# A change to a kernel

A Trainium2 kernel in Tile. Each change is traced through the code before it is run; then its result is given, and at the end why.

## The inputs

From the reference program:

~~~python
kernel_name = 'mk_flamingo_gated_d1_seqx_r4_439fe1'
~~~

The reference program's inputs, by name, type and shape:

~~~text
x: float32 [8, 256, 512]
ctx_2048: float32 [8, 256, 512]
g_xattn: float32 [1]
g_ffn: float32 [1]
L0_xattn_Wq: float32 [1024, 512]
L0_xattn_Wk: float32 [512, 128]
L0_xattn_Wv: float32 [512, 128]
L0_xattn_Wsk: float32 [512, 128]
L0_xattn_Wsv: float32 [512, 128]
L0_xattn_Wo: float32 [512, 512]
L0_ffn_w_router: float32 [512, 128]
L0_ffn_w_gate: float32 [512, 2048]
L0_ffn_w_up: float32 [512, 2048]
L0_ffn_w_down: float32 [256, 512]
L0_ffn_amplitudes: float32 [128, 8, 2]
L0_ffn_expert_scale: float32 [128]
L0_ffn_shared_w_gate: float32 [512, 512]
L0_ffn_shared_w_up: float32 [512, 512]
L0_ffn_shared_w_down: float32 [512, 512]
~~~

## The kernel

This version passes the check below. Parts that the changes do not touch are left out, as marked.

~~~python
from contextlib import ExitStack
from math import prod
import concourse.bass as bass
import concourse.tile as tile
from concourse import mybir
from concourse._compat import with_exitstack
from concourse.masks import make_identity
F32 = mybir.dt.float32
I32 = mybir.dt.int32
AF = mybir.ActivationFunctionType
ALU = mybir.AluOpType
AX = mybir.AxisListType
P = 128
B, T, HID = 8, 256, 512
NT = T // P
NC = HID // P
H, HK, D = 32, 8, 16
G = H // HK
NPAIR = HK // 2
Q = 32
NB = T // Q
NW = 3
WIN = 64
COLS = 2 * NW * Q
NK, I = 8, 256
E, TOPK = 128, 4
SI = 512
NSI = SI // P
LN_EPS, EPS = 1e-5, 1e-8
MASKED = 1e32
# ... lines 31 to 54 left out
):
    nc = tc.nc
    const = ctx.enter_context(tc.tile_pool(name="const", bufs=1))
    one = ctx.enter_context(tc.tile_pool(name="one", bufs=1))
    two = ctx.enter_context(tc.tile_pool(name="two", bufs=2))
    three = ctx.enter_context(tc.tile_pool(name="three", bufs=3))
    four = ctx.enter_context(tc.tile_pool(name="four", bufs=4))
    small = ctx.enter_context(tc.tile_pool(name="small", bufs=4))
    PS = bass.MemoryType.PSUM
    ps_sc = ctx.enter_context(tc.tile_pool(name="ps_sc", bufs=4, space=PS))
    ps_one = ctx.enter_context(tc.tile_pool(name="ps_one", bufs=1, space=PS))
    ps_gu = ctx.enter_context(tc.tile_pool(name="ps_gu", bufs=1, space=PS))
    sums = ctx.enter_context(
        tc.tile_pool(name="sums", bufs=1, space=bass.MemoryType.DRAM)
    )
    turns = [0]
    def next_bank(name):
        turns[0] += 1
        return ps_gu.tile([P, 2, T], F32, tag=f"gu{turns[0] % 3}", name=name)
    def other_bank(n, name):
        return ps_gu.tile([P, 2 * T], F32, tag=f"gu{n}", name=name)
# ... lines 76 to 78 left out
    GAP = 0.007
    def hold():
        me = object()
        queue.append(me)
        while queue[0] is not me or now[0] < given[0] + GAP:
            yield 0.4
    def give():
        queue.pop(0)
        given[0] = now[0]
    loaded = {}
    def load(b):
        xt = three.tile([P, NT, HID], F32, tag="x", name=f"x_{b}")
        nc.sync.dma_start(xt, x[b].rearrange("(t p) d -> p t d", p=P))
        return xt
    def load_context(b):
        ctT = one.tile([P, NC, T], F32, tag="shT" if b == 1 else "ctT", name=f"ctT_{b}")
        nc.sync.dma_start(ctT, context_t[b].rearrange("(c p) t -> p c t", p=P))
        return ctT
    def weight(src, rows, cols, name, eng):
        t = const.tile([P, rows // P, cols], F32, tag=name, name=name)
        eng.dma_start(t, src.rearrange("(c p) n -> p c n", p=P))
        return t
    x_0 = three.tile([P, NT, HID], F32, tag="x", name="x_0")
# ... lines 102 to 106 left out
    wq_sb = const.tile([P, 2 * NC, HID], F32, tag="wq", name="wq")
    for half, eng in enumerate((nc.scalar, nc.sync)):
# ... lines 109 to 117 left out
    ident = const.tile([P, P], F32, tag="ident", name="ident")
    make_identity(nc, ident)
    neghalf = const.tile([P, NT], F32, tag="neghalf", name="neghalf")
    nc.gpsimd.memset(neghalf, -0.5)
    def norm(xt, tiles, name):
        n = len(tiles)
        stats = small.tile([P, NT, 6], F32, tag="stats", name=f"st_{name}")
        mv = small.tile([P, NT, 2], F32, tag="mv", name=f"mv_{name}")
# ... lines 126 to 128 left out
        veps = small.tile([P, NT], F32, tag="veps", name=f"ve_{name}")
        nc.vector.tensor_scalar(veps[:, :n], mv[:, :n, 1], LN_EPS, None, op0=ALU.add)
        rstd = small.tile([P, NT], F32, tag="rstd", name=f"rs_{name}")
        nc.gpsimd.tensor_tensor(rstd[:, :n], veps[:, :n], neghalf[:, :n], ALU.pow)
        def normed():
            xns = []
            for j, t in enumerate(tiles):
                xn = two.tile([P, HID], F32, tag="xn", name=f"xn_{name}_{t}")
                nc.vector.tensor_scalar(
                    xn, xt[:, t, :], mv[:, j, 0:1], rstd[:, j : j + 1],
                    op0=ALU.subtract, op1=ALU.mult,
                )
                xns.append(xn)
            return xns
        return normed
    def transposed(dst, src, t, name, bank):
        pt = bank([P, NC, P], f"tr_{name}_{t}")
        for c in range(NC):
            nc.tensor.transpose(pt[:, c, :], src[:, c * P : (c + 1) * P], ident)
        return lambda: nc.scalar.copy(dst[:, :, t * P : (t + 1) * P], pt)
    first_normed = [norm(loaded[0][0], [t], f"a0_{t}")()[0] for t in range(NT)]
    rows_i = const.tile([P, 1], I32, tag="rows_i", name="rows_i")
    nc.gpsimd.iota(rows_i, pattern=[[0, 1]], base=0, channel_multiplier=1)
    odd_i = const.tile([P, 1], I32, tag="odd_i", name="odd_i")
# ... lines 153 to 155 left out
    kmask = const.tile([P, 2], F32, tag="kmask", name="kmask")
    nc.vector.tensor_copy(kmask[:, 1:2], odd_i)
    nc.vector.tensor_scalar(
        kmask[:, 0:1], kmask[:, 1:2], -1.0, 1.0, op0=ALU.mult, op1=ALU.add
    )
    dist = three.tile([P, NPAIR, COLS], F32, tag="pr", name="dist")[:, 0, : NW * Q]
    slope = const.tile([P, 1], F32, tag="slope", name="slope")
    for g in range(G):
        d = dist[g * Q : (g + 1) * Q, :]
        nc.gpsimd.iota(
            d, pattern=[[-1, NW * Q]], base=WIN, channel_multiplier=1,
            allow_small_or_imprecise_dtypes=True,
        )
        nc.gpsimd.affine_select(
# ... lines 170 to 177 left out
    nbias = const.tile([P, HK, NW * Q], F32, tag="nbias", name="nbias")
    for kv in range(HK):
        nc.gpsimd.tensor_scalar(
            nbias[:, kv], dist, slope, 2.0 ** (-8.0 * G * kv / H), op0=ALU.mult, op1=ALU.mult
        )
    vpad = const.tile([P, NT * 2, (2 * HK + 1) * D], F32, tag="vpad", name="vpad")
    nc.gpsimd.memset(vpad.rearrange("p a n -> p (a n)"), 0.0)
    vbd = const.tile([P, P // Q, NT * 2, HK, 2 * D], F32, tag="vbd", name="vbd")
    gates = const.tile([P, 2], F32, tag="gates", name="gates")
    tg = const.tile([P, 2], F32, tag="tg", name="tg")
    wo_sb = const.tile([P, 2, 2, HID], F32, tag="wo", name="wo")
    mix = const.tile([E, NK], F32, tag="mix", name="mix")
    later = {}
    def other_weights():
        nc.sync.dma_start(gates[:, 0:1], g_xattn.partition_broadcast(P))
        nc.sync.dma_start(gates[:, 1:2], g_ffn.partition_broadcast(P))
        wo_v = wo.rearrange("(c kg r) n -> c r kg n", c=4, kg=4)
        for c in range(4):
            nc.sync.dma_start(
                wo_sb[c * 32 : (c + 1) * 32].rearrange("r kh gp n -> r (kh gp) n"), wo_v[c]
            )
        amp = const.tile([E, NK, 2], F32, tag="amp", name="amp")
        nc.sync.dma_start(amp, amplitudes)
        escale = const.tile([E, 1], F32, tag="escale", name="escale")
        nc.sync.dma_start(escale, expert_scale.rearrange("(e o) -> e o", o=1))
        later["wr"] = weight(w_router, HID, E, "wr", nc.sync)
        return amp, escale
    def first_weights():
        for k in (2, 3, 0, 1):
            for g in range(1, 5):
                load_gu(k, g)
            if k == 2:
                yield 1.0
                later["wd"] = weight(w_down, I, HID, "wd", nc.sync)
                later["sd"] = weight(sw_down[SI // 2 :], SI // 2, HID, "sd", nc.sync)
            if k == 3:
                yield 2.0
                yield from first_sums(2)
                yield 1.0
                yield from first_sums(3)
        yield 3.0
        yield from first_sums(0)
        yield 1.0
        yield from first_sums(1)
    def first_sums(k):
        sub(k, 1, nc.gpsimd)
        yield 1.0
        sub(k, 3, nc.gpsimd)
        keep(k, 1)
        yield 1.0
        sub(k, 2)
        keep(k, 3)
        yield 1.0
        sub(k, 4)
        keep(k, 2)
        yield 1.0
        keep(k, 4)
        summed.add(k)
    def coefficients(amp, escale):
        nc.scalar.activation(tg, gates, AF.Tanh)
        psq = const.tile([E, NK, 2], F32, tag="psq", name="psq")
        nc.gpsimd.tensor_tensor(psq, amp, amp, ALU.mult)
        nc.gpsimd.tensor_tensor(mix, psq[:, :, 0], psq[:, :, 1], ALU.add)
        msum = const.tile([E, 1], F32, tag="msum", name="msum")
        nc.vector.tensor_reduce(msum, mix, AX.X, ALU.add)
        nc.vector.tensor_scalar(msum, msum, EPS, None, op0=ALU.add)
        mrec = const.tile([E, 1], F32, tag="mrec", name="mrec")
        nc.vector.reciprocal(mrec, msum)
        nc.vector.tensor_scalar(mix, mix, mrec, escale, op0=ALU.mult, op1=ALU.mult)
        nc.vector.tensor_scalar(mix, mix, 0.5, None, op0=ALU.mult)
    wgu = {}
    PIECES = NK + 2
    HALF = HID // 2
    scratch = {
        (k, g): sums.tile([P, 2, I], F32, tag=f"s{k}_{g}", name=f"s{k}_{g}")
        for k in range(NK)
        for g in range(1, 5)
    }
    summed = set()
    def load_gu(i, g):
        b, k = divmod(i, PIECES)
        if b >= B or (k >= NK and g > 2):
            return
        wgu[i, g] = ts = [
            two.tile([P, 2, I], F32, tag=f"w{g}{j}", name=f"w{g}{j}_{i}")
            for j in range(1 if g == 3 else 2)
        ]
        if k >= NK:
            for half in range(2):
                nc.sync.dma_start(ts[half], (sw_gate if g == 1 else sw_up)[k - NK, half])
            return
        if g != 3 or k not in summed:
            nc.sync.dma_start(ts[0], (w_gate, w_gate, w_up, w_up)[g - 1][k, int(g in (2, 4))])
        if k in summed:
            nc.sync.dma_start(ts[-1], scratch[k, g])
    def load_down(b, ic):
        wgu[b, "sd", ic] = t = two.tile([P, 2, I], F32, tag="w30", name=f"sd_{b}_{ic}")
        nc.sync.dma_start(t.rearrange("p c n -> p (c n)"), sw_down[ic * P : (ic + 1) * P, :])
    def after(i, g):
        b, k = divmod(i, PIECES)
        if g < 3:
            load_gu(i + 2, g)
        elif k < NK - 2:
            load_gu(i + 2, g)
        elif g == 3:
            load_down(b, k - (NK - 2))
        else:
            load_gu((b + 1) * PIECES + k - NK + 2, g)
    AFTER, BEFORE = 1.8, 0.8
    projected = {}
    ready = set()
    def project_first():
        xt, ctT = loaded[0]
        xnT = two.tile([P, NC, T], F32, tag="xo", name="xnT_0")
        kT = two.tile([P, 2, 2, T], F32, tag="kT", name="kT_0")
        qT = two.tile([P, NB, G, Q], F32, tag="qT", name="qT_0")
        tiles = [slice(t * P, (t + 1) * P) for t in range(NT)]
        def early(name, parts):
            bank = ps_sc.tile([P, 512], F32, tag="sc", name=name)
            return bank.rearrange("p (a n) -> p a n", a=parts)
        def keys(pk, s, cols):
            w_sb, src = ((wsk_sb, ctT), (wk_sb, xnT))[s]
            for c in range(NC):
                nc.tensor.matmul(
                    pk[:, s, cols], lhsT=w_sb[:, c, :], rhs=src[:, c, cols],
                    start=(c == 0), stop=(c == NC - 1),
                )
        def put_keys(pk, s, cols):
            for par in range(2):
                nc.scalar.activation(
                    kT[:, par, s, cols], pk[:, s, cols], AF.Copy, scale=kmask[:, par : par + 1]
                )
        def queries(pq, g, cols, cs):
            for c in cs:
                nc.tensor.matmul(
                    pq, lhsT=wq_sb[:, c, g * P : (g + 1) * P],
                    rhs=(ctT if c < NC else xnT)[:, c % NC, cols],
                    start=(c == 0), stop=(c == 2 * NC - 1),
                )
        def put_queries(pq, g, t):
            blocks = slice(t * NB // NT, (t + 1) * NB // NT)
            nc.scalar.activation(
                qT[:, blocks, g, :], pq.rearrange("p (b q) -> p b q", q=Q), AF.Copy, scale=-0.25
            )
        pk = early("pk_0", 2)
        keys(pk, 0, slice(0, T))
        pqs = [next_bank(f"pq_0_{g}")[:, 0, :P] for g in range(G - 1)]
        pqs.append(ps_one.tile([P, P], F32, tag="one", name="pq_0_3"))
        for g in range(G):
            queries(pqs[g], g, tiles[0], range(NC))
        put_keys(pk, 0, slice(0, T))
        transposed(xnT, first_normed[0], 0, "x0", lambda shape, name: early(name, NC))()
        keys(pk, 1, tiles[0])
# ... lines 331 to 337 left out
        evict = transposed(
            xnT, first_normed[1], 1, "x0",
            lambda shape, name: next_bank(name).rearrange("p t (a n) -> p (t a) n", n=P),
        )
        yield 0.5
        evict()
        pk = next_bank("pk_0_1")
        keys(pk, 1, tiles[1])
        yield 0.6
        put_keys(pk, 1, tiles[1])
        pv = next_bank("pv_0").rearrange("p t (s n) -> p t s n", s=2)
        for t in range(NT):
            for s, (w_sb, src) in enumerate(((wsv_sb, ctT), (wv_sb, xnT))):
# ... lines 351 to 364 left out
    def diagonals(qd, eng):
        for g in range(G):
            at = D * (1 - g % 2)
            eng.dma_start(
                vbd[g * Q : (g + 1) * Q, qd].rearrange("p a k r -> p a (k r)"),
                vpad[qd * Q : (qd + 1) * Q, :, at : at + 2 * HK * D],
            )
    def put_values(pv):
        nc.scalar.copy(
            vpad[:, :, D:].rearrange("p a (k r) -> p a k r", r=2 * D)[:, :, :, :D],
            pv.rearrange("p t s (k d) -> p (t s) k d", d=D),
        )
    def project(b):
        def own():
            yield from hold()
        def bank(shape, name):
            return ps_one.tile(shape, F32, tag="one", name=name)
# ... lines 382 to 392 left out
        xnT = two.tile([P, NC, T], F32, tag="xo", name=f"xnT_{b}")
# ... lines 394 to 400 left out
        kT = two.tile([P, 2, 2, T], F32, tag="kT", name=f"kT_{b}")
        yield from own()
        pk = bank([P, 2, T], f"pk_{b}")
        for s, (w_sb, src) in enumerate(((wsk_sb, ctT), (wk_sb, xnT))):
# ... lines 405 to 417 left out
        qT = two.tile([P, NB, G, Q], F32, tag="qT", name=f"qT_{b}")
# ... lines 419 to 448 left out
    def attention(b):
# ... lines 450 to 452 left out
        oT = two.tile([P, 2, 2, T], F32, tag="xo", name=f"oT_{b}")
# ... lines 454 to 459 left out
        def seen(row, qb):
            return row.rearrange("p (s k) -> p s k", s=2)[:, :, max(0, NW - 1 - qb) * Q :]
        taken = [0]
        def bank(name):
            taken[0] += 1
            if b == 0 and taken[0] > 4 * NPAIR and taken[0] % 6 < 2:
                return other_bank(taken[0] % 6, name)
            return ps_sc.tile([P, 2 * COLS + P], F32, tag="sc", name=name)
# ... lines 468 to 497 left out
        def exponentials():
            for part, nmax, den in exps:
                nc.scalar.activation(
                    part, part, AF.Exp, bias=nmax, scale=-1.0, accum_out=den
                )
            exps.clear()
        exps = []
        def divide(i, j, pr, den):
            rden = small.tile([P, NPAIR], F32, tag="rden", name=f"rd_{b}_{i}_{j}")
            nc.vector.reciprocal(rden, den)
            for p in range(NPAIR):
                part = seen(pr[:, p, :], groups[i][1] + j)
                nc.gpsimd.tensor_scalar(
                    part, part, rden[:, p : p + 1], 1.0, op0=ALU.mult, op1=ALU.mult
                )
        def turn(u, pr, pt):
            qb = groups[u // 2][1] + u % 2
            lo = max(0, NW - 1 - qb) * Q
            nc.vector.transpose(
                pt[:, u % 4].rearrange("p c (s k) -> p (c s) k", s=2)[:, :, lo:],
                pr.rearrange("p c (s k) -> p (c s) k", s=2)[:, :, lo:],
            )
        def values(m, s, pt, scs):
            par, qb0 = groups[2 * m]
            kbs = range(max(0, qb0 - NW + 1), qb0 + P // Q)
            for kb in kbs:
                lo, hi = max(kb, qb0) - qb0, min(kb + NW - qb0, P // Q)
                for c in range(NPAIR):
                    for gp in range(2):
# ... lines 527 to 532 left out
                        )
                        nc.tensor.matmul(
                            scs[gp][
                                32 * c : 32 * (c + 1), 2 * COLS + lo * Q : 2 * COLS + hi * Q
# ... lines 537 to 540 left out
                            rhs=moving,
                            start=(kb == kbs[0] and s == 0),
                            stop=(kb == kbs[-1] and s == 1),
                            skip_group_check=True,
                        )
        def take(m, scs):
            par, qb0 = groups[2 * m]
            for gp in range(2):
                nc.scalar.copy(
                    oT[:, gp, par, qb0 * Q : qb0 * Q + P], scs[gp][:, 2 * COLS :]
                )
        n = len(groups)
        prs, dens, pts = {}, {}, {}
        for u in range(2 * n + 4):
            i, j = divmod(u, 2)
            m = i // 2 - 1 if i >= 3 and i % 2 else None
            if j == 0:
                if i < n:
                    scs = score(i)
                elif m is not None:
                    scs = [bank(f"sc_{b}_{i}_{p}") for p in range(2)]
            if m is not None:
                values(m, j, pts[m], scs)
            exponentials()
            if i < n:
                prs[u] = three.tile([P, NPAIR, COLS], F32, tag="pr", name=f"pr_{b}_{u}")
                nmax = small.tile([P, NPAIR], F32, tag="nmax", name=f"nm_{b}_{u}")
                dens[u] = small.tile([P, NPAIR], F32, tag="den", name=f"dn_{b}_{u}")
            yield 1.0
            for step, ps in enumerate(((2,), (3,), (0, 1))):
                if b > 0 and u in (1, 2) and step < 2:
                    diagonals(2 * (u - 1) + step, nc.sync)
                exponentials()
                for p in ps:
                    if i < n:
                        soften(i, j, p, scs, prs[u], nmax, dens[u])
                if step == (0 if b > 0 else 1) and 0 <= u - 1 < 2 * n:
                    divide((u - 1) // 2, (u - 1) % 2, prs[u - 1], dens.pop(u - 1))
                if step == (1 if b > 0 else 2) and 0 <= u - 2 < 2 * n:
                    k = (u - 2) // 4
                    if (u - 2) % 4 == 0:
                        pts[k] = two.tile(
                            [P, P // Q, NPAIR, COLS], F32, tag="pt", name=f"pt_{b}_{k}"
                        )
                    turn(u - 2, prs.pop(u - 2), pts[k])
                if step == 1 and j == 1 and m is not None:
                    take(m, scs)
                    if m == n // 4 - 1:
                        start(tail(b, 0, oT), 0.30 if b > 0 else 0.22, total=37.0)
                if u < 2 * n + 2:
                    yield 1.0 if i < n else 0.8
        start(tail(b, 1, oT), 0.31 if b > 0 else 0.16, total=37.0)
        yield 0.1
    hTs, coef, turned = {}, {}, set()
    sides = {}
    def token_sums(b, hT):
        sT = one.tile([P, NC, T], F32, tag="sT", name=f"sT_{b}").rearrange(
            "p s (c n) -> p s c n", n=P
        )
        a11, a12 = hT[:, : NC // 2, :P], hT[:, NC // 2 :, :P]
        a21, a22 = hT[:, : NC // 2, P:], hT[:, NC // 2 :, P:]
        nc.vector.tensor_add(sT[:, 0], a21, a22)
        nc.vector.tensor_sub(sT[:, 1], sT[:, 0], a11)
        nc.vector.tensor_sub(sT[:, 2], a11, a21)
        nc.vector.tensor_sub(sT[:, 3], a12, sT[:, 1])
        return sT
    def tail(b, t, oT):
        mine = []
        def take_bank():
            mine.append(b > 0 or "fed" in ready)
            if mine[-1]:
                yield from hold()
        def give_bank():
            if mine[-1]:
                give()
        def bank(shape, name):
            if mine[-1]:
                return ps_one.tile(shape, F32, tag="one", name=name)
            flat = other_bank(2 - 2 * t, name)[:, : prod(shape[1:])]
            return flat.rearrange("p (a n) -> p a n", a=shape[1]) if len(shape) == 3 else flat
        n = f"{b}_{t}"
        xt, _ = loaded[b]
        yield 2.0
        while t > 0 and (b, t - 1) not in turned:
            yield 0.4
        yield from take_bank()
        po = bank([P, HID], f"po_{n}")
        for ch in range(4):
            nc.tensor.matmul(
                po, lhsT=oT[:, ch // 2, ch % 2, t * P : (t + 1) * P],
                rhs=wo_sb[:, ch % 2, ch // 2, :], start=(ch == 0), stop=(ch == 3),
            )
        yield 4.5
        nc.vector.scalar_tensor_tensor(
            out=xt[:, t, :], in0=po, scalar=tg[:, 0:1], in1=xt[:, t, :],
            op0=ALU.mult, op1=ALU.add,
        )
        give_bank()
# ... lines 639 to 642 left out
        if t == 0:
            hTs[b] = two.tile([P, NC, T], F32, tag="hT", name=f"hT_{b}")
        hT = hTs[b]
        yield from take_bank()
        evict = transposed(hT, xn, t, f"f{b}", bank)
        yield 2.5
        evict()
        give_bank()
        yield 2.5
        turned.add((b, t))
        if t == NT - 1:
            sides[b] = token_sums(b, hT)
        yield from take_bank()
        pl = bank([P, E], f"pl_{n}")
        for c in range(NC):
            nc.tensor.matmul(
                pl, lhsT=hT[:, c, t * P : (t + 1) * P], rhs=later["wr"][:, c, :],
                start=(c == 0), stop=(c == NC - 1),
            )
        yield 3.5
        nmax = small.tile([P, 1], F32, tag="rnm", name=f"rnm_{n}")
        nc.vector.tensor_reduce(nmax, pl, AX.X, ALU.max, negate=True)
        prob = one.tile([P, E + 4], F32, tag="prob", name=f"prob_{n}")
        nc.gpsimd.memset(prob[:, E:], -1.0)
        den = small.tile([P, 1], F32, tag="rdn", name=f"rdn_{n}")
# ... lines 668 to 670 left out
        rden = small.tile([P, 1], F32, tag="rrd", name=f"rrd_{n}")
        nc.vector.reciprocal(rden, den)
        nc.vector.tensor_scalar(prob[:, :E], prob[:, :E], rden, None, op0=ALU.mult)
        top = small.tile([P, 8], F32, tag="top", name=f"top_{n}")
        nc.vector.max(out=top, in_=prob[:, :E])
        tsum = small.tile([P, 1], F32, tag="tsum", name=f"tsum_{n}")
        nc.vector.tensor_reduce(tsum, top[:, :TOPK], AX.X, ALU.add)
        nc.vector.memset(top[:, TOPK:], -1.0)
        rest = one.tile([P, E + 4], F32, tag="rest", name=f"rest_{n}")
        nc.vector.match_replace(out=rest, in_to_replace=top, in_values=prob, imm_value=0.0)
        sel = rest[:, :E]
        nc.vector.tensor_sub(sel, prob[:, :E], sel)
        nc.vector.tensor_scalar(tsum, tsum, EPS, None, op0=ALU.add)
        rts = small.tile([P, 1], F32, tag="rts", name=f"rts_{n}")
        nc.vector.reciprocal(rts, tsum)
        yield 4.0
        yield from take_bank()
        pst = bank([P, P], f"pst_{n}")
        nc.tensor.transpose(pst, sel, ident)
        yield 2.5
        selT = one.tile([P, P], F32, tag="selT", name=f"selT_{n}")
        nc.scalar.copy(selT, pst)
        give_bank()
        yield 1.5
        yield from take_bank()
        pc = bank([P, NK], f"pc_{n}")
        nc.tensor.matmul(pc, lhsT=selT, rhs=mix, start=True, stop=True)
        yield 2.5
        cf = small.tile([P, NK], F32, tag="cf", name=f"cf_{n}")
        nc.vector.tensor_scalar(cf, pc, rts, None, op0=ALU.mult)
        give_bank()
        coef[b, t] = cf
        yield 0.0
    def sub(k, which, eng=None):
        (b11, t1), (b21, t2), (b12,), (b22, t4) = (wgu[k, g] for g in range(1, 5))
        out, one, other = {
            1: (t1, b12, b11), 2: (t2, b22, t1), 3: (b12, b22, b12), 4: (t4, b21, t2)
        }[which]
        (eng or (nc.vector if which in (1, 3) else nc.gpsimd)).tensor_sub(out, one, other)
    def keep(k, *groups):
        for g in groups:
            nc.sync.dma_start(scratch[k, g], wgu[k, g][-1])
    stored = set()
    def tanh(gate, name):
        th = four.tile([P, I], F32, tag="th", name=name)
        nc.scalar.activation(th, gate, AF.Tanh, scale=0.5)
        return th
    def silu2(th, gate):
        nc.vector.scalar_tensor_tensor(
            out=th, in0=th, scalar=1.0, in1=gate, op0=ALU.add, op1=ALU.mult
        )
    def feed_forward(b):
        while b > 0 and b - 1 not in stored:
            yield 0.2
        while b not in sides:
            yield 0.2
        ready.add("fed")
        hT = hTs[b]
        xt, _ = loaded[b]
        mixed = [one.tile([P, I], F32, tag=f"mixed{t}", name=f"mixed_{b}_{t}") for t in range(NT)]
        ths = {}
        sT = sides.pop(b)
        lower, upper = range(NC // 2), range(NC // 2, NC)
        sides_of = {
            1: [hT[:, c, :P] for c in lower],
            2: [hT[:, c, :P] for c in upper],
            3: [sT[:, 3, c, :] for c in lower],
            4: [hT[:, c, P:] for c in upper],
            5: [sT[:, 0, c, :] for c in lower],
            6: [sT[:, 1, c, :] for c in lower],
            7: [sT[:, 2, c, :] for c in lower],
        }
        weights_of = {1: (1, 0), 5: (1, 1), 2: (2, 0), 6: (2, 1), 7: (3, 0), 3: (4, 0), 4: (4, 1)}
        def block(k, m, dst, first=False):
            g, j = weights_of[m]
            w = wgu[b * PIECES + k, g][j]
            for c in range(NC // 2):
                nc.tensor.matmul(
                    dst, lhsT=sides_of[m][c], rhs=w[:, c, :],
                    start=(first and c == 0), stop=(c == NC // 2 - 1), skip_group_check=True,
                )
        odd, even, tiles = {}, {}, {}
        def tmp(pool, tag, k):
            t = tiles[tag, k] = pool.tile([P, I], F32, tag=tag, name=f"{tag}_{b}_{k}")
            return t
        def one_and_five(k):
            odd[k] = next_bank(f"m15_{b}_{k}")
            block(k, 1, odd[k][:, 0, :], first=True)
            block(k, 5, odd[k][:, 1, :])
            after(b * PIECES + k, 1)
        def keep_one_and_five(k):
            nc.scalar.copy(tmp(two, "u", k), odd[k][:, 0, :])
            nc.scalar.copy(tmp(two, "m5", k), odd[k][:, 1, :])
        def seven_and_six(k):
            even[k] = next_bank(f"m76_{b}_{k}")
            block(k, 7, even[k][:, 0, :], first=True)
            block(k, 6, even[k][:, 1, :])
            after(b * PIECES + k, 3)
        def keep_seven(k):
            u, m7 = tiles["u", k], tmp(two, "m7", k)
            nc.scalar.copy(m7, even[k][:, 0, :])
            yield 0.6
            nc.vector.tensor_add(u, u, even[k][:, 1, :])
            nc.gpsimd.tensor_add(m7, m7, u)
            nc.gpsimd.tensor_add(m7, m7, tiles.pop(("m5", k)))
        def two_and_three(k):
            block(k, 2, odd[k][:, 0, :])
            block(k, 3, odd[k][:, 1, :])
            after(b * PIECES + k, 2)
        def first_tile(k):
            bank = odd.pop(k)
            nc.vector.tensor_add(tmp(one, "up0", k), tiles["u", k], bank[:, 1, :])
            th = tanh(bank[:, 0, :], f"th_{b}_0_{k}")
            yield 0.6
            silu2(th, bank[:, 0, :])
            ths[k, 0] = th
        def four(k):
            block(k, 4, even[k][:, 0, :])
            after(b * PIECES + k, 4)
        def second_gate(k):
            gate = tmp(one, "gate1", k)
            nc.vector.tensor_add(gate, tiles.pop(("u", k)), even.pop(k)[:, 0, :])
            yield 0.5
            th = tanh(gate, f"th_{b}_1_{k}")
            yield 0.6
            silu2(th, gate)
            ths[k, 1] = th
        def mix_product(k, t):
            th, up = ths.pop((k, t)), tiles.pop(("m7" if t else "up0", k))
            nc.vector.scalar_tensor_tensor(
                out=th if k else mixed[t], in0=th, scalar=coef[b, t][:, k : k + 1], in1=up,
                op0=ALU.mult, op1=ALU.mult,
            )
            if k:
                nc.gpsimd.tensor_add(mixed[t], mixed[t], th)
        for k in range(NK):
            late = b == 0 and k > 3
            more = b == 0 and 3 < k + 1 < NK
            one_and_five(k)
            if late:
                keep(k, 3)
            if k:
                yield from first_tile(k - 1)
            yield 1.13 if k else 1.73
            if k:
                four(k - 1)
            keep_one_and_five(k)
            if k:
                mix_product(k - 1, 0)
                yield 0.86
            if late:
                keep(k, 2)
            seven_and_six(k)
            if k:
                yield from second_gate(k - 1)
            if more:
                sub(k + 1, 1)
            yield 0.63 if k else 1.73
            if late:
                keep(k, 4)
                summed.add(k)
            two_and_three(k)
            if k:
                mix_product(k - 1, 1)
            yield from keep_seven(k)
            if more:
                sub(k + 1, 3)
                sub(k + 1, 2)
                sub(k + 1, 4)
            yield 1.13
            if more:
                keep(k + 1, 1)
        i = b * PIECES + NK
        shT = one.tile([P, NSI, T], F32, tag="shT", name=f"shT_{b}")
        def act(ic, pg):
            th = tanh(pg[:, 0, :], f"sth_{b}_{ic}")
            yield 0.7
            silu2(th, pg[:, 0, :])
            nc.vector.scalar_tensor_tensor(
                out=shT[:, ic, :], in0=th, scalar=0.5, in1=pg[:, 1, :],
                op0=ALU.mult, op1=ALU.mult,
            )
        last = None
        for ic in range(NSI):
            pg = next_bank(f"ps_{b}_{ic}")
            for j in range(2):
                w = wgu[i + ic // 2, j + 1]
                for c in range(NC):
                    nc.tensor.matmul(
                        pg[:, j, :], lhsT=w[c // 2][:, c % 2, ic % 2 * P : (ic % 2 + 1) * P],
                        rhs=hT[:, c, :], start=(c == 0), stop=(c == NC - 1),
                    )
                if ic == 0:
                    if j == 0:
                        yield from first_tile(NK - 1)
                        yield 1.13
                        four(NK - 1)
                        mix_product(NK - 1, 0)
                        yield 0.86
                    else:
                        yield from second_gate(NK - 1)
                        yield 0.63
            if ic % 2:
                for g in range(1, 3):
                    after(i + ic // 2, g)
            cost = 3.46 if ic > 0 else 0.0
            if last is not None:
                yield from act(*last)
                cost -= 0.7
            last = ic, pg
            if ic == 1:
                mix_product(NK - 1, 1)
            yield cost
            if ic == 2:
                pm = next_bank(f"pm_{b}").rearrange("p t (j n) -> p t j n", j=2)
                for t in range(NT):
                    for j in range(2):
                        nc.tensor.transpose(
                            pm[:, t, j, :], mixed[t][:, j * P : (j + 1) * P], ident
                        )
        mT = one.tile([P, NT, 2, P], F32, tag="mT", name=f"mT_{b}")
        nc.scalar.copy(mT, pm)
        late = act(*last)
        down = [wgu[b, "sd", ic].rearrange("p c n -> p (c n)") for ic in range(NSI // 2)]
        down += [later["sd"][:, ic, :] for ic in range(NSI // 2)]
        pds = []
        for t in range(NT):
            po = next_bank(f"pd_{b}_{t}").rearrange("p a n -> p (a n)")
            pds.append(po)
            for ic in range(NSI // 2):
                nc.tensor.matmul(
                    po, lhsT=shT[:, ic, t * P : (t + 1) * P], rhs=down[ic],
                    start=(ic == 0), stop=False,
                )
        for k in range(2):
            load_gu((b + 1) * PIECES + k, 3)
        cost = 3.46
        for step in late:
            yield step
            cost -= step
        yield cost
        for t, po in enumerate(pds):
            inner = [(mT[:, t, j, :], later["wd"][:, j, :]) for j in range(2)]
            inner += [
                (shT[:, ic, t * P : (t + 1) * P], down[ic]) for ic in range(NSI // 2, NSI)
            ]
            for j, (lhsT, rhs) in enumerate(inner):
                nc.tensor.matmul(po, lhsT=lhsT, rhs=rhs, start=False, stop=(j == len(inner) - 1))
            yield 3.46
            nc.vector.scalar_tensor_tensor(
                out=xt[:, t, :], in0=po, scalar=tg[:, 1:2], in1=xt[:, t, :],
                op0=ALU.mult, op1=ALU.add,
            )
            nc.sync.dma_start(out[b, t * P : (t + 1) * P, :], xt[:, t, :])
        stored.add(b)
    EARLY, FIRST = -0.2, -0.04
    active = []
    def start(gen, length, at=None, total=8.0):
        active.append([now[0] if at is None else at, gen, length / total])
    def once(what, *args):
        what(*args)
        yield 0.0
    def run(until):
        while active:
            item = min(active, key=lambda a: a[0])
            if item[0] >= until:
                return
            now[0] = item[0]
            cost = next(item[1], None)
            if cost is None:
                active.remove(item)
            else:
                item[0] += cost * item[2]
    with tc.manual_schedule():
        first = project_first()
        next(first)
        coef_in = other_weights()
        start(attention(0), 0.42, at=-0.62, total=74.1)
        start(first, 0.12, at=-0.615, total=7.1)
        start(project(1), 0.54, at=-0.54, total=44.0)
        start(first_weights(), 0.42, at=-0.52, total=25.0)
        start(once(coefficients, *coef_in), 1.0, at=-0.46)
        at = -0.2
        while 0 not in sides:
            at += 0.005
            run(at)
        for b in range(B):
            if b > 0:
                run(b + EARLY)
                if b + 1 < B:
                    start(attention(b + 1), 0.86, at=b + EARLY, total=74.1)
                run(float(b))
                at = float(b)
            else:
                start(attention(1), 0.74, at=max(at, FIRST), total=74.1)
            start(feed_forward(b), b + 1.0 - at, at=at, total=73.2)
            if b + 2 < B:
                start(project(b + 2), 0.62, at=b + (0.01 if b > 0 else -0.06), total=60.0)
        run(float(B + 1))
_INS = [
    "x", "ctx_2048", "g_xattn", "g_ffn",
    "L0_xattn_Wq", "L0_xattn_Wk", "L0_xattn_Wv", "L0_xattn_Wsk", "L0_xattn_Wsv", "L0_xattn_Wo",
# ... lines 973 to 976 left out
def kernel(**inputs):
    import numpy as np
    import concourse.bacc as bacc
    from concourse.bass_utils import run_bass_kernel_spmd
    nc = bacc.Bacc("TRN2", target_bir_lowering=False, num_devices=1)
    arrays, args = {}, []
    for name in _INS:
# ... lines 984 to 986 left out
        if name == "ctx_2048":
            a = a.transpose(0, 2, 1)
        if name.endswith(("w_gate", "w_up")):
            a = a.reshape(2, 2, P, -1, I).transpose(3, 0, 2, 1, 4)
        a = np.ascontiguousarray(a)
        arrays[f"in_{name}"] = a
        args.append(
            nc.dram_tensor(f"in_{name}", a.shape, mybir.dt.from_np(a.dtype), kind="ExternalInput").ap()
        )
    args.append(nc.dram_tensor("out_0", (B, T, HID), F32, kind="ExternalOutput").ap())
    with tile.TileContext(nc) as tc:
        gated_block(tc, *args)
    r = run_bass_kernel_spmd(nc, [arrays], core_ids=[0])
    return r.results[0]["out_0"]
~~~

## The check

Each version is built for the chip and then run in the instruction-level simulator with its race detector on. The run must end, and the outputs must be finite and agree with the reference within bounds. A version can fail by a data race, a semaphore race, a deadlock, NaN or inf, wrong values, a read of memory that it has not written, or a refusal by the build. The simulator fills memory that was never written with NaN and refuses most reads of bytes that still belong to an earlier tile. Tile gives a tile its slot at its first write; tiles of one tag take their slots in the order in which the code first writes them, while other ready work may be reordered; a deadlock over slots is found when the kernel is built. The race detector takes semaphore waits and drains, with what follows from them, as order. Queue order serves between TensorE's matmuls and transposes, except in the row-tile case below; on another engine it does not order a compute instruction's write after an earlier compute instruction's read, whatever the distance. It also counts as data races, when nothing orders them, two engines on one PSUM bank and 32-partition quadrant, reads included; two matmuls from different row tiles of one tiling mode into one bank and quadrant; and two Pool instructions in which different Q7 cores both read or both write the same 16 partitions, the cores being counted from each operand's start partition. A wait on an engine's compute instruction covers its earlier compute instructions. Most reads of SBUF or PSUM bytes last written under another tensor's name are refused, padding included.

## Change 1, to the kernel above

~~~diff
--- before.py
+++ after.py
@@ -209,7 +209,10 @@
             if k == 2:
                 yield 1.0
                 later["wd"] = weight(w_down, I, HID, "wd", nc.sync)
-                later["sd"] = weight(sw_down[SI // 2 :], SI // 2, HID, "sd", nc.sync)
+                later["sd"] = sd = const.tile([P, NSI // 2, HID], F32, tag="sd", name="sd")
+                nc.sync.dma_start(
+                    sd, sw_down.rearrange("(j o p) n -> o p j n", o=2, p=P)[1]
+                )
             if k == 3:
                 yield 2.0
                 yield from first_sums(2)
@@ -250,24 +253,22 @@
     HALF = HID // 2
     scratch = {
         (k, g): sums.tile([P, 2, I], F32, tag=f"s{k}_{g}", name=f"s{k}_{g}")
-        for k in range(NK)
+        for k in range(PIECES)
         for g in range(1, 5)
     }
     summed = set()
     def load_gu(i, g):
         b, k = divmod(i, PIECES)
-        if b >= B or (k >= NK and g > 2):
+        if b >= B:
             return
         wgu[i, g] = ts = [
             two.tile([P, 2, I], F32, tag=f"w{g}{j}", name=f"w{g}{j}_{i}")
             for j in range(1 if g == 3 else 2)
         ]
-        if k >= NK:
-            for half in range(2):
-                nc.sync.dma_start(ts[half], (sw_gate if g == 1 else sw_up)[k - NK, half])
-            return
         if g != 3 or k not in summed:
-            nc.sync.dma_start(ts[0], (w_gate, w_gate, w_up, w_up)[g - 1][k, int(g in (2, 4))])
+            of_bases, of_shared = ((w_gate, sw_gate), (w_up, sw_up))[(g - 1) // 2]
+            src = of_bases[k] if k < NK else of_shared[k - NK]
+            nc.sync.dma_start(ts[0], src[int(g in (2, 4))])
         if k in summed:
             nc.sync.dma_start(ts[-1], scratch[k, g])
     def load_down(b, ic):
@@ -275,14 +276,10 @@
         nc.sync.dma_start(t.rearrange("p c n -> p (c n)"), sw_down[ic * P : (ic + 1) * P, :])
     def after(i, g):
         b, k = divmod(i, PIECES)
-        if g < 3:
+        if g == 3 and k >= NK:
+            load_down(b, 2 * (k - NK))
+        else:
             load_gu(i + 2, g)
-        elif k < NK - 2:
-            load_gu(i + 2, g)
-        elif g == 3:
-            load_down(b, k - (NK - 2))
-        else:
-            load_gu((b + 1) * PIECES + k - NK + 2, g)
     AFTER, BEFORE = 1.8, 0.8
     projected = {}
     ready = set()
@@ -744,11 +741,21 @@
         def block(k, m, dst, first=False):
             g, j = weights_of[m]
             w = wgu[b * PIECES + k, g][j]
-            for c in range(NC // 2):
-                nc.tensor.matmul(
-                    dst, lhsT=sides_of[m][c], rhs=w[:, c, :],
-                    start=(first and c == 0), stop=(c == NC // 2 - 1), skip_group_check=True,
-                )
+            if k < NK:
+                for c in range(NC // 2):
+                    nc.tensor.matmul(
+                        dst, lhsT=sides_of[m][c], rhs=w[:, c, :],
+                        start=(first and c == 0), stop=(c == NC // 2 - 1), skip_group_check=True,
+                    )
+                return
+            for ic in range(2):
+                cols = slice(ic * P, (ic + 1) * P)
+                for c in range(NC // 2):
+                    nc.tensor.matmul(
+                        dst[:, cols], lhsT=w[:, c, cols], rhs=sides_of[m][c],
+                        start=(first and ic == c == 0), stop=(c == NC // 2 - 1),
+                        skip_group_check=True,
+                    )
         odd, even, tiles = {}, {}, {}
         def tmp(pool, tag, k):
             t = tiles[tag, k] = pool.tile([P, I], F32, tag=tag, name=f"{tag}_{b}_{k}")
@@ -797,15 +804,24 @@
             ths[k, 1] = th
         def mix_product(k, t):
             th, up = ths.pop((k, t)), tiles.pop(("m7" if t else "up0", k))
+            if k >= NK:
+                nc.vector.scalar_tensor_tensor(
+                    out=shT[:, 2 * (k - NK) : 2 * (k - NK) + 2, t * P : (t + 1) * P],
+                    in0=th.rearrange("p (c n) -> p c n", n=P), scalar=0.5,
+                    in1=up.rearrange("p (c n) -> p c n", n=P), op0=ALU.mult, op1=ALU.mult,
+                )
+                return
             nc.vector.scalar_tensor_tensor(
                 out=th if k else mixed[t], in0=th, scalar=coef[b, t][:, k : k + 1], in1=up,
                 op0=ALU.mult, op1=ALU.mult,
             )
             if k:
                 nc.gpsimd.tensor_add(mixed[t], mixed[t], th)
-        for k in range(NK):
+        for k in range(PIECES):
             late = b == 0 and k > 3
-            more = b == 0 and 3 < k + 1 < NK
+            more = b == 0 and 3 < k + 1 < PIECES
+            if k == NK:
+                shT = one.tile([P, NSI, T], F32, tag="shT", name=f"shT_{b}")
             one_and_five(k)
             if late:
                 keep(k, 3)
@@ -840,88 +856,60 @@
             yield 1.13
             if more:
                 keep(k + 1, 1)
-        i = b * PIECES + NK
-        shT = one.tile([P, NSI, T], F32, tag="shT", name=f"shT_{b}")
-        def act(ic, pg):
-            th = tanh(pg[:, 0, :], f"sth_{b}_{ic}")
-            yield 0.7
-            silu2(th, pg[:, 0, :])
-            nc.vector.scalar_tensor_tensor(
-                out=shT[:, ic, :], in0=th, scalar=0.5, in1=pg[:, 1, :],
-                op0=ALU.mult, op1=ALU.mult,
-            )
-        last = None
-        for ic in range(NSI):
-            pg = next_bank(f"ps_{b}_{ic}")
-            for j in range(2):
-                w = wgu[i + ic // 2, j + 1]
-                for c in range(NC):
-                    nc.tensor.matmul(
-                        pg[:, j, :], lhsT=w[c // 2][:, c % 2, ic % 2 * P : (ic % 2 + 1) * P],
-                        rhs=hT[:, c, :], start=(c == 0), stop=(c == NC - 1),
-                    )
-                if ic == 0:
-                    if j == 0:
-                        yield from first_tile(NK - 1)
-                        yield 1.13
-                        four(NK - 1)
-                        mix_product(NK - 1, 0)
-                        yield 0.86
-                    else:
-                        yield from second_gate(NK - 1)
-                        yield 0.63
-            if ic % 2:
-                for g in range(1, 3):
-                    after(i + ic // 2, g)
-            cost = 3.46 if ic > 0 else 0.0
-            if last is not None:
-                yield from act(*last)
-                cost -= 0.7
-            last = ic, pg
-            if ic == 1:
-                mix_product(NK - 1, 1)
-            yield cost
-            if ic == 2:
-                pm = next_bank(f"pm_{b}").rearrange("p t (j n) -> p t j n", j=2)
-                for t in range(NT):
-                    for j in range(2):
-                        nc.tensor.transpose(
-                            pm[:, t, j, :], mixed[t][:, j * P : (j + 1) * P], ident
-                        )
-        mT = one.tile([P, NT, 2, P], F32, tag="mT", name=f"mT_{b}")
-        nc.scalar.copy(mT, pm)
-        late = act(*last)
-        down = [wgu[b, "sd", ic].rearrange("p c n -> p (c n)") for ic in range(NSI // 2)]
-        down += [later["sd"][:, ic, :] for ic in range(NSI // 2)]
-        pds = []
-        for t in range(NT):
-            po = next_bank(f"pd_{b}_{t}").rearrange("p a n -> p (a n)")
-            pds.append(po)
-            for ic in range(NSI // 2):
-                nc.tensor.matmul(
-                    po, lhsT=shT[:, ic, t * P : (t + 1) * P], rhs=down[ic],
-                    start=(ic == 0), stop=False,
-                )
-        for k in range(2):
-            load_gu((b + 1) * PIECES + k, 3)
-        cost = 3.46
-        for step in late:
-            yield step
-            cost -= step
-        yield cost
-        for t, po in enumerate(pds):
-            inner = [(mT[:, t, j, :], later["wd"][:, j, :]) for j in range(2)]
-            inner += [
-                (shT[:, ic, t * P : (t + 1) * P], down[ic]) for ic in range(NSI // 2, NSI)
-            ]
-            for j, (lhsT, rhs) in enumerate(inner):
-                nc.tensor.matmul(po, lhsT=lhsT, rhs=rhs, start=False, stop=(j == len(inner) - 1))
-            yield 3.46
+        down = [
+            wgu[b, "sd", ic].rearrange("p c n -> p (c n)") if ic % 2 == 0
+            else later["sd"][:, ic // 2, :]
+            for ic in range(NSI)
+        ]
+        last = PIECES - 1
+        def shared(po, t, ic, **flags):
+            nc.tensor.matmul(po, lhsT=shT[:, ic, t * P : (t + 1) * P], rhs=down[ic], **flags)
+        def mixture(po, t, j):
+            nc.tensor.matmul(
+                po, lhsT=mT[:, t, j, :], rhs=later["wd"][:, j, :], start=False, stop=False
+            )
+        def put(po, t):
             nc.vector.scalar_tensor_tensor(
                 out=xt[:, t, :], in0=po, scalar=tg[:, 1:2], in1=xt[:, t, :],
                 op0=ALU.mult, op1=ALU.add,
             )
             nc.sync.dma_start(out[b, t * P : (t + 1) * P, :], xt[:, t, :])
+        po0 = next_bank(f"pd_{b}_0").rearrange("p a n -> p (a n)")
+        for ic in range(2):
+            shared(po0, 0, ic, start=(ic == 0), stop=False)
+        yield from first_tile(last)
+        yield 1.13
+        four(last)
+        mix_product(last, 0)
+        yield 0.86
+        pm = next_bank(f"pm_{b}").rearrange("p t (j n) -> p t j n", j=2)
+        for t in range(NT):
+            for j in range(2):
+                nc.tensor.transpose(pm[:, t, j, :], mixed[t][:, j * P : (j + 1) * P], ident)
+        yield from second_gate(last)
+        mT = one.tile([P, NT, 2, P], F32, tag="mT", name=f"mT_{b}")
+        nc.scalar.copy(mT, pm)
+        shared(po0, 0, 3, start=False, stop=False)
+        yield 0.86
+        mix_product(last, 1)
+        for j in range(2):
+            mixture(po0, 0, j)
+        yield 1.73
+        shared(po0, 0, 2, start=False, stop=True)
+        po1 = next_bank(f"pd_{b}_1").rearrange("p a n -> p (a n)")
+        shared(po1, 1, 0, start=True, stop=False)
+        load_gu((b + 1) * PIECES, 3)
+        shared(po1, 1, 1, start=False, stop=False)
+        yield 2.6
+        put(po0, 0)
+        for j in range(2):
+            mixture(po1, 1, j)
+        yield 1.73
+        shared(po1, 1, 2, start=False, stop=False)
+        load_gu((b + 1) * PIECES + 1, 3)
+        shared(po1, 1, 3, start=False, stop=True)
+        yield 2.5
+        put(po1, 1)
         stored.add(b)
     EARLY, FIRST = -0.2, -0.04
     active = []
@@ -963,7 +951,7 @@
                 at = float(b)
             else:
                 start(attention(1), 0.74, at=max(at, FIRST), total=74.1)
-            start(feed_forward(b), b + 1.0 - at, at=at, total=73.2)
+            start(feed_forward(b), b + 1.0 - at, at=at, total=71.7)
             if b + 2 < B:
                 start(project(b + 2), 0.62, at=b + (0.01 if b > 0 else -0.06), total=60.0)
         run(float(B + 1))
~~~

### Trace

1. The diff, in order.
- `first_weights`: `later["sd"]`, tag "sd", [128, 2, 512], now takes `sw_down` rows with o = 1.
- `scratch`: keys for k = 8, 9 are added in DRAM.
- `load_gu`: g = 3, 4 and the sums now also serve k = 8, 9.
- `after`: g = 3 with k >= 8 loads `sd` 0 or 2 (tag "w30"); everything else loads i + 2.
- `block`: for k >= 8 the weight is `lhsT` and the output is [units, tokens].
- `mix_product`: for k >= 8 it writes `shT`. The loop runs over 10 pieces, and `shT` is created at k = 8.
- The tail of `feed_forward` is rewritten: banks po0, pm, po1, and late loads into "w30".
- `total` goes from 73.2 to 71.7.

2. Weight indices. `((w_gate, sw_gate), (w_up, sw_up))[(g - 1) // 2]` gives gate for g = 1, 2 and up for g = 3, 4, with half `int(g in (2, 4))`. g = 1..4 are therefore b11, b21, b12, b22, as `sub` unpacks them. The removed code took `sw_gate[k - NK, half]` with the same layout. Indices agree.

3. Down rows. `"(j o p) n -> o p j n"`[1] holds row 256j + 128 + p, which is chunk 1 for j = 0 and chunk 3 for j = 1. `load_down(b, 2 * (k - NK))` gives chunks 0 and 2. `down[ic]` picks even chunks from wgu and odd ones from `later`. All four match.

4. Are the sums for k = 8, 9 ready before use? In batch 0, `more` holds for k + 1 = 4..9, so `sub(8, ..)` runs at k = 7 and `sub(9, ..)` at k = 8, on tiles loaded two trips earlier. `keep(9, 1)` is emitted at k = 8, `keep(9, 3)` before `after(9, 3)`, `keep(9, 2)` before `after(9, 2)`, and `keep(9, 4)` before `four(9)`. Every read precedes the load that replaces the tile. In batch 1, `k in summed` holds and `scratch` was written.

5. PSUM bits for the transposed block. For m = 1, ic = 0, c = 0 has start, which clears the bank's bits. ic = 0, c = 1 adds; ic = 1, c = 0 meets clear bits and overwrites. m = 5 overwrites the other half, and m = 2, 3 add. The Trainium skill's PSUM page states exactly this: `first_mm` clears bits over the bank, and later writes overwrite where clear. Each operand is [128, 128] into `dst[:, cols]`. Values hold.

6. Banks. Counting odd8 as 0: even8 = 1, odd9 = 2, even9 = 0, po0 = 1, pm = 2, po1 = 0. odd8 is last read in `first_tile(8)` before even9; even8 in `second_gate(8)` before po0; odd9 in `first_tile(9)` before pm; even9 in `second_gate(9)` before po1. Next batch: po0 and pm are read before bank 1 and bank 2 return. The order holds.

7. Tag "w30", two slots: w3_8, w3_9, sd0, sd2, then w3_10, w3_11. sd0 is last read by `shared(po1, 1, 0)`, directly before `load_gu((b + 1) * PIECES, 3)`. sd2 is last read by `shared(po1, 1, 2)`, before the other load. No inversion here.

8. Output sums. po0 receives ic 0, 1, 3, both mixtures, then 2 with stop. po1 receives 0, 1, both mixtures, 2, 3. `shT` for t = 0, chunks 0-1 comes from `mix_product(8, 0)` on trip 9; chunks 2-3 from `mix_product(9, 0)`, before `shared(po0, 0, 3)`. `mixed` is complete after `mix_product(7, 1)` on trip 8, before pm. Complete.

9. Which single-slot tiles now live longer? `shT_0` shares a slot with `ctT_1`, whose readers in `project(1)` end near time 0, long before trip 9. `sT` comes from `one`, bufs = 1, and `sides_of` 3, 5, 6, 7 read it. Its last reader was block 3 of k = 7; it is now block 3 of k = 9. When does `token_sums(b + 1)` write the next `sT`?

10. Costs in `feed_forward`. Trip 0: 1.73 + 1.73 + 0.6 + 1.13 = 5.19. Each later trip: 0.6 + 1.13 + 0.86 + 1.1 + 0.63 + 0.6 + 1.13 = 6.05. `two_and_three(9)` is reached at 5.19 + 8 × 6.05 + 4.32 = 57.91, or 0.808 of a unit at 71.7. Before, block 3 of k = 7 came at 5.19 + 36.3 + 4.32 = 45.81, or 0.626 at 73.2.

11. The end adds 0.6 + 1.13 + 0.86 + 1.1 + 0.86 + 1.73 + 2.6 + 1.73 + 2.5 = 13.11, so the sum is 5.19 + 54.45 + 13.11 = 72.75, above 71.7. Each batch overruns by 0.0146, and the next waits on `b - 1 not in stored`. The lag grows to about 0.088 by batch 6. Old costs summed to 72.62 against 73.2, with no such lag.

12. The writer. `attention(b + 1)` starts at b - 0.2 with 0.86 / 74.1 = 0.0116 per cost. `groups` is left out; 8 query blocks × 2 parities, two per group, give n = 8. Printed yields up to the end are 16 × 4 + 2 × 3.4 + 2 = 72.8, so `tail(b + 1, 1)` starts between b + 0.645 and b + 0.66. Its rate is 0.31 / 37 = 0.00838. Printed costs before `token_sums` are 2.0 + 4.5 + 2.5 + 2.5 = 11.5; lines 639 to 642 and the holds add an unseen amount. All printed tail yields sum to 25.5 of 37, leaving about 11.5 for everything hidden.

13. Batch 6: the last read of sT_6 is emitted near 6 + 0.088 + 0.808 = 6.896. Even if all hidden cost came first, `token_sums(7)` would be at about 6.66 + 23 × 0.00838 = 6.853. A likelier figure is 6.79. The first write of sT_7 therefore precedes remaining reads of sT_6. The old last read, near 6.626, preceded even 6.645 + 0.096 = 6.741.

14. Consequence. The Vector write `nc.vector.tensor_add(sT[:, 0], a21, a22)` needs the only slot, held until block 3 of piece 9. Those matmuls follow work needing Vector results: even9 takes odd8's bank, which `first_tile(8)` frees by Vector reads, and odd9 takes even7's bank, freed by `second_gate(7)`. At 6.79 to 6.85, before 6.088 + (5.19 + 48.4) / 71.7 = 6.835 or shortly after, `first_tile(8)` or later Vector work is still unissued. Under `tc.manual_schedule()` the Vector queue would follow the code's order, so Vector waits for TensorE and TensorE for Vector. If the latest estimate applied, `second_gate(8)`'s Vector work lies around it and the cycle would be less sure; batches 2 to 5 show the same inversion with smaller lag.

15. Weighing. Algebra, indices, banks and "w30" order all close. The lengthened life of the single-slot `sT`, with `token_sums` of the following batch emitted inside it, is the one fault found, and the build would meet it as a slot cycle. The doubt lies in hidden tail costs and in how strictly the manual schedule keeps order. The forecast is a deadlock.

Verdict before the run: it deadlocks (chance of passing: 27 in 100).

### Result

The version deadlocked.

~~~text
DeadlockException: Deadlock detected!
Tile sT_7_11929 (needed by I-11930, InstTensorTensor from kernel.py::599) is waiting for a slot of tag 'sT' of pool 'one' (bufs=1); all of that tag's slots are held by sT_6_10560.
Tile m15_6_9_11994 (needed by I-11995, InstMatmult from kernel.py::754) is waiting for a slot of tag 'gu2' of pool 'ps_gu' (bufs=1); all of that tag's slots are held by m76_6_7_11863.
Tile w10_71_12003 (needed by I-12005, InstDMACopy from kernel.py::271) is waiting for a slot of tag 'w10' of pool 'two' (bufs=2); all of that tag's slots are held by w10_69_11833, w10_70_11907.
If the tiles on a line above must be live at the same time, raise bufs= for their tag or give some of them another tag.
  line 985, in kernel: with tile.TileContext(nc) as tc:
~~~

## Trying a fix

Steps 9 and 12 to 14 found it: sT_7's Vector write waits for sT_6, whose matmuls come after m15_6_9, itself waiting for m76_6_7 and later Vector reads. w10_71 waits downstream. sT_7 needs other bytes; the equal-sized "ctT" slot is idle after project(7) and costs no space.

~~~diff
--- before.py
+++ after.py
@@ -592,7 +592,7 @@
     sides = {}
     def token_sums(b, hT):
-        sT = one.tile([P, NC, T], F32, tag="sT", name=f"sT_{b}").rearrange(
-            "p s (c n) -> p s c n", n=P
-        )
+        sT = one.tile(
+            [P, NC, T], F32, tag="ctT" if b == B - 1 else "sT", name=f"sT_{b}"
+        ).rearrange("p s (c n) -> p s c n", n=P)
         a11, a12 = hT[:, : NC // 2, :P], hT[:, NC // 2 :, :P]
         a21, a22 = hT[:, : NC // 2, P:], hT[:, NC // 2 :, P:]
~~~

No later context follows ctT_7, and project(7), planned to end near 5.63, should release it well before sT_7 is written near 6.8. The message shows sT_6 already placed, so earlier batches passed this point. Size and shape are equal, so the space total stays. Remaining risks are a left-out late reader of ctT_7, and a second cycle or wrong value in the rewritten tail, which the deadlock hid. Chance of passing: 83 in 100.

The patched version gave wrong values.

~~~text
output 0 (8, 256, 512): relative error 1.226e-01 (under 2e-2 is asked for); farthest at (7, 14, 102): -1.7565478086471558 for -14.240416526794434
~~~

### A second try, on top of the first

The run shows the slot cycle is gone, with a second fault behind it; only the farthest error, at batch 7, is named. Algebra, weight indices and PSUM flags of the new pieces recount correctly. What the change also broke is pacing: printed costs are 5.19 + 9 × 6.05 + 13.11 = 72.75, but `total=71.7`, so each batch overruns and waits on `stored`. `vpad` and `vbd` are single "const" tiles rewritten per batch, so only emission order says whose values `diagonals` copies; a late `put_values` gives wrong numbers without a race or NaN. Likely left-out `project` lines wait for batches to be stored and so inherit the lag, greatest at the end. A repair can supply a total above 72.75; the former 73.2 restores the pace where the lag begins.

~~~diff
--- before.py
+++ after.py
@@ -952,5 +952,5 @@
             else:
                 start(attention(1), 0.74, at=max(at, FIRST), total=74.1)
-            start(feed_forward(b), b + 1.0 - at, at=at, total=71.7)
+            start(feed_forward(b), b + 1.0 - at, at=at, total=73.2)
             if b + 2 < B:
                 start(project(b + 2), 0.62, at=b + (0.01 if b > 0 else -0.06), total=60.0)
~~~

At 73.2 a batch needs 72.75 / 73.2 = 0.994 of its span, so every batch is stored before the next begins and no lag builds. Last reads of `sT` move earlier against the next sums, which favours the slot order. The link from lag to wrong values rests on left-out lines of `project`; if the error lies elsewhere it will remain. No space is added. Chance of passing: 46 in 100.

The patched version passed the check.

The run confirms, in the simulator and not on a chip, that `total=73.2` removes the wrong values left by the first try. The road through `vpad` and `project` is a guess at left-out lines. The patch cures both faults for the check, though batch 7's sums now depend on `ctT_7`'s release. Neither hunk is shown to suffice alone, and earlier hand-overs of `sT` still rest on yield costs, which `token_sums` could replace by an explicit condition.

## Why change 1 failed

The deciding rule, from the code and the message: under `tc.manual_schedule()`, a single-slot tile's next write must be emitted after every step of the writing engine, here Vector, that its old readers need. Before the change the last read of `sT` came at piece 7, ahead of the next batch's `token_sums`; nothing else protected it. The last batch's sums now use a slot with no later context, so their write no longer waits for those readers.

The second rule is that work which several generators emit around tiles shared under one name keeps its values only while the emission order holds. There Tile orders what it is given and cannot tell whose values were meant. The former total exceeded the summed yields, which kept the batches in step. The runs tie the wrong values to the pace, since only `total` changed between them; which shared tile was hit is not shown.

On a chip. The build stops while the instructions are being ordered, so no program exists and nothing reaches a chip.

The trace in hindsight. Steps 9, 11 and 14 decided it: the longer life of `sT`, the overrun, and `odd9` needing the bank that `second_gate(7)` frees.

Step 4, "tiles loaded two trips earlier", is false: `sub(8, ..)` runs on trip 7, and its tiles load on trips 6 and 7.

Step 14, "At 6.79 to 6.85", is mostly too late. The message puts the write before `second_gate(7)`, which comes at cost 50.13, about 6.787 with the step's lag and slightly more if the 0.2 waiting steps in `feed_forward` add to the lag, so at most the lower end can hold.

Steps 12 to 14 rested on the left-out `groups` and tail costs. "batches 2 to 5 show the same inversion" is unsupported as to a deadlock: `sT_6` held the slot, so the earlier hand-overs succeeded. Likely tail 7 ran sooner because batch 6 starts no `project`.

Step 15 named `sT` as "the one fault found". The lag of step 11 was a fault of its own: with the deadlock gone the values were still wrong, and they came right in the patched version once the total was raised.

To carry over. When a change lengthens the reads of a tile with one slot, find where the next tile of that tag is first written in emission order, and check that no step the old readers need stands behind that write on its engine. Tie the write to the last reader rather than to summed yield costs. Where yields pace several generators, recount their sum against the total: a drift can change which values a shared tile holds.
